# A change to a kernel

A Trainium2 kernel in raw Bass. Each change is traced through the code before it is run; then its result is given, and at the end why.

## The inputs

From the reference program:

~~~python
kernel_name = 'mk_xattn_ffn_d2_seqx_r4_6bf1f6'
~~~

The reference program's inputs, by name, type and shape:

~~~text
x: float32 [16, 128, 512]
ctx_2048: float32 [16, 128, 512]
L0_xattn_Wi: float32 [1536, 16]
L0_xattn_bi: float32 [16]
L0_xattn_Wf: float32 [1536, 16]
L0_xattn_bf: float32 [16]
L0_xattn_ln_scale: float32 [512]
L0_ffn_rms_weight: float32 [512]
L0_ffn_router_w: float32 [512, 8]
L0_ffn_w_gate: float32 [8, 512, 256]
L0_ffn_w_up: float32 [8, 512, 256]
L0_ffn_w_down: float32 [8, 256, 512]
L0_ffn_sw_gate: float32 [512, 256]
L0_ffn_sw_up: float32 [512, 256]
L0_ffn_sw_down: float32 [256, 512]
L1_xattn_q_w: float32 [512, 2048]
L1_xattn_q_b: float32 [2048]
L1_xattn_k_w: float32 [512, 2048]
L1_xattn_k_b: float32 [2048]
L1_xattn_v_w: float32 [512, 2048]
L1_xattn_v_b: float32 [2048]
L1_xattn_ki_w: float32 [512, 2048]
L1_xattn_ki_b: float32 [2048]
L1_xattn_vi_w: float32 [512, 2048]
L1_xattn_vi_b: float32 [2048]
L1_xattn_o_w: float32 [2048, 512]
L1_xattn_o_b: float32 [512]
L1_xattn_nq_s: float32 [2048]
L1_xattn_nkt_s: float32 [2048]
L1_xattn_nki_s: float32 [2048]
L1_ffn_weight: float32 [512, 512]
L1_ffn_bias: float32 [512]
~~~

## The kernel

This version passes the check below. Parts that the changes do not touch are left out, as marked.

~~~python
from contextlib import ExitStack
import numpy as np
import concourse.bass as bass
from concourse import mybir
F32 = mybir.dt.float32
F32R = mybir.dt.float32r
BF16 = mybir.dt.bfloat16
U32 = mybir.dt.uint32
ALU = mybir.AluOpType
ACT = mybir.ActivationFunctionType
AX = mybir.AxisListType.X
P = 128
B, S, D = 16, 128, 512
T = B * S
C = D // P
GB = 4
G = B // GB
N = GB * S
H0, DH0 = 16, 32
E, F = 8, 256
FC = F // P
TILES = 2 * T // P + E - 1
H1, DH1 = 16, 128
INNER = H1 * DH1
FAR = 1e30
FIRST = 1
DEFERRED = [(2, G - 1), (3, G - 1)]
PARKED = 146144
TAIL = (1, G - 1)
TAIL_W, TAIL_V = 119328, 193568
WO, Q_AHEAD = 129760, 195296
# ... lines 32 to 38 stand in the diff
class Own:
    def __init__(self, eng, sem):
        self.eng, self.sem, self.base, self.done, self.i, self.per = eng, sem, 0, 0, 0, 0
    def enter(self, i, per):
        self.base, self.done, self.i, self.per = self.base + self.done, 0, i, per
    def leave(self, trips):
        assert self.done == self.per, (self.done, self.per)
        self.base, self.done, self.i, self.per = self.base + trips * self.per, 0, 0, 0
    def __call__(self, ins):
        ins.then_inc(self.sem, 1)
        self.done += 1
        self.eng.wait_ge(self.sem, self.i * self.per + (self.base + self.done))
class Phase:
    over = []
    def __init__(self, nc, name):
        self.nc, self.name, self.stack, self.sems = nc, name, ExitStack(), []
    def __enter__(self):
        self.stack.__enter__()
        return self
    def __exit__(self, *a):
        self.stack.__exit__(*a)
        Phase.over.append(self.sems)
    @classmethod
    def clear_over(cls, nc):
        for sems in cls.over:
            if sems:
                nc.clear_and_free_semaphores(sems)
        cls.over = []
    def sb(self, name, shape, dt=F32):
        return self.stack.enter_context(self.nc.sbuf_tensor(f"{self.name}_{name}", shape, dt))
    def sem(self, name):
# ... lines 70 to 77 left out
def three_passes(nc, out, lead_l, trail_l, lead_r, trail_r, first, last):
    nc.tensor.matmul(out, lead_l, lead_r, start=first, stop=False)
    nc.tensor.matmul(out, lead_l, trail_r, start=False, stop=False)
    return nc.tensor.matmul(out, trail_l, lead_r, start=False, stop=last)
# ... lines 82 to 120 left out
def values_and_gates(nc, K, M, A, E1, x_split, lead, trail, keep, a, v_dram, tail_dram, split_dram, xn_dram, ct_dram, g_dram):
    with Phase(nc, "values") as ph:
# ... lines 123 to 125 left out
        OF = [(q, g * GB + b) for q, g in FOURS for b in range(GB)]
        UNITS = len(OF)
        OPENS = [OF.index((q, 0)) for q in range(QUADS)] + [UNITS]
# ... lines 129 to 131 left out
        GATES = [20 + (UNITS - 13 - 20) // 3 * g for g in range(G)]
# ... lines 133 to 141 left out
        wl, wt = E1.split[:, :, 0], E1.split[:, :, 1]
# ... lines 143 to 176 left out
        ps = K.ps
# ... lines 178 to 180 left out
        def _(sp):
# ... lines 182 to 204 left out
            def load_g(k):
                sp.dma_start(A.gmax[:, k, :], g_dram[k * 2 * N:(k + 1) * 2 * N].partition_broadcast(P)
                             ).then_inc(A.g_ring[k], 16)
# ... lines 208 to 213 left out
            for u in range(UNITS):
# ... lines 215 to 250 left out
                for g in range(G):
                    if u == GATES[g] + 4:
# ... lines 253 to 255 left out
                        if g == G - 1:
                            for c in range(C):
                                sp.dma_start(A.kT[:, c, :], ct_dram[c, :, 0:N]).then_inc(A.kT_ring[c], 16)
                    if u == GATES[g] + 9:
# ... lines 260 to 262 left out
                        if g == 2:
                            sp.wait_ge(wt_done, QUADS * C)
                            sp.wait_ge(g_stored, 16)
                            load_g(2)
                            load_g(3)
                        if g == G - 1:
                            sp.wait_ge(xT_stored, 16 * G)
                            sp.wait_ge(x_product, G * C)
                            for c in range(2):
                                sp.dma_start(A.q[:, c, :], xn_dram[c, :, 0:N]).then_inc(A.q_ring[c], 16)
                            load_g(0)
                            load_g(1)
# ... lines 275 to 305 left out
        def _(act):
# ... lines 307 to 337 left out
            for u in range(GB, UNITS):
# ... lines 339 to 393 left out
        def _(dve):
# ... lines 395 to 454 left out
            for u in range(GB, UNITS):
# ... lines 456 to 493 left out
        def _(pe):
# ... lines 495 to 576 left out
            for u in range(GB, UNITS):
# ... lines 578 to 590 left out
def tail_unit(nc, ps, split, tail_w, b):
    rows = slice(b * S, (b + 1) * S)
    for c in range(C):
        ins = three_passes(nc, ps[:, TAIL_BANKS[b], :], split[:, 1, 0, c, rows], split[:, 1, 1, c, rows], tail_w[:, 0, c],
                           tail_w[:, 1, c], c == 0, c == C - 1)
    return ins
def heads_and_keys(nc, K, M, A, E1, tail_dram, tail_w, tail_v, ctx_dram, ln_scale, xn_dram, ct_dram, g_dram, split_dram, b_dram, k_dram, rk):
    PER = H0
    PAIRS = PER // 2
# ... lines 600 to 604 left out
    AHEAD = 5
    UNITS = PER * G
# ... lines 607 to 612 left out
    KEY_BANKS = (6, 7, 1)
# ... lines 614 to 620 left out
    with Phase(nc, "heads") as ph:
        sb, sem = ph.sb, ph.sem
        ctx, kT, q, gmax = A.ctx, A.kT, A.q, A.gmax
        loaded_ctx, g_ring, q_ring, kT_ring = A.loaded_ctx, A.g_ring, A.q_ring, A.kT_ring
# ... lines 625 to 643 left out
        split, raw, wl, wt = E1.split, A.raw, A.wl, A.wt
        loaded_w = sem("loaded_w")
        own_dve, own_pool, ctx1_done = sem("own_dve"), sem("own_pool"), sem("ctx1_done")
        qk, masked, dec_done, c_done, pv, h_done = (
            sem("qk"), sem("masked"), sem("dec_done"), sem("c_done"), sem("pv"), sem("h_done"))
# ... lines 649 to 654 left out
        product, key_done, ksq_done, total_done = sem("product"), sem("key_done"), sem("ksq_done"), sem("total_done")
        sums, rk_done = sem("sums"), sem("rk_done")
        csum_done, cmean_done, ht_done, quad_turned = sem("csum_done"), sem("cmean_done"), sem("ht_done"), sem("quad_turned")
        tail_loaded, tail_product, tail_kept = sem("tail_loaded"), sem("tail_product"), sem("tail_kept")
        held_act, held_pool, held_sp = sem("held_act"), sem("held_pool"), sem("held_sp")
        def after(g, n):
            if n < PER:
                return g, n
            return ((g + 1) % G if isinstance(g, int) else within(nc, (g + 1) & (G - 1), G - 1)), n - PER
# ... lines 664 to 667 left out
        def lagging(g, n, step):
            q, m = divmod(n, PER)
            if not isinstance(g, int) or 0 <= (g + q) * PER + m < UNITS:
                step(g + q, m)
        def keys_at(g, n, off, step, first):
            if first and n + off < PER:
# ... lines 674 to 682 left out
        early_agg, early_root, early_ms, early_rms = sem("early_agg"), sem("early_root"), sem("early_ms"), sem("early_rms")
        late_agg, late_root = sem("late_agg"), sem("late_root")
        cut_lead, cut_trail = sem("cut_lead"), sem("cut_trail")
        EARLY = (G - 1) * GB
        block = ph.block()
        ps = K.ps
        @block.sync
        def _(sp):
            def load_ctx(g, b):
                sp.dma_start(ctx[:, b, :], ctx_dram[bass.ds(g * GB + b, 1)].rearrange("b s d -> s (b d)")
                             ).then_inc(loaded_ctx, 16)
            def load_q(g, c):
                sp.dma_start(q[:, c % 2, :], xn_dram[c, :, bass.ds(g * N, N)]).then_inc(q_ring[c % 2], 16)
            def load_kT(g, c):
                sp.dma_start(kT[:, c, :], ct_dram[c, :, bass.ds(g * N, N)]).then_inc(kT_ring[c], 16)
            def load_g(g, k):
                sp.dma_start(gmax[:, k % 4, :], g_dram[bass.ds((g * PAIRS + k) * 2 * N, 2 * N)]
                             .partition_broadcast(P)).then_inc(g_ring[k % 4], 16)
            sp.dma_start(kbias[:], b_dram.rearrange("(h p) -> p h", p=P), allow_slow_non_contiguous=True
                         ).then_inc(kbias_loaded, 16)
            sp.dma_start(lnb[:], ln_scale.partition_broadcast(P)).then_inc(loaded_w, 16)
            def next_raw(g, m):
                u = unit_number(g, m)
                v = FORMED[u] if u in FORMED else u if u < 2 else 0
                if v % 2 and v // 2 + 2 < VISITS // 2:
                    sp.wait_ge(wt_done, v + 1)
                    A.load_raw(sp, (v // 2 + 2) % (PER // 2))
            def body(g, first, last=False):
                for n in range(PER):
                    if not first and not last and n == PER - 2 - LAG:
# ... lines 713 to 734 stand in the diff
                        load_ctx(1, n - 1)
                    if g + 2 < G and n == PER - GB:
                        sp.wait_ge(ctx1_done, g + 2)
                    if g + 2 < G and n >= PER - GB:
                        load_ctx(g + 2, n - PER + GB)
                    if first and LAG <= n < LAG + 2 * C:
                        A.load_split(sp, 1, n - LAG)
                    if n == LAG and last:
                        sp.wait_ge(A.v_stored, 16 * ((H1 // 4 * G - len(DEFERRED)) // 2))
                        for w, at in zip(E1.weights, (0, C * F, 2 * C * F)):
                            rows = w.shape[0] // P
                            sp.dma_start(E1.raw[:, at:at + rows * w.shape[-1]].rearrange("p (c f) -> p c f", c=rows),
                                         w.rearrange("(c p) f -> p c f", p=P)).then_inc(E1.loaded, 16)
                        sp.dma_start(E1.wcol[:], E1.rms.rearrange("(c p) -> p c", p=P), allow_slow_non_contiguous=True
                                     ).then_inc(E1.small_loaded, 16)
                        sp.dma_start(E1.rw[:], E1.router.rearrange("(c p) e -> p c e", p=P)).then_inc(E1.small_loaded, 16)
                    keys_at(g, n, 1, next_raw, first)
            sp.wait_ge(qk, 4)
            load_q(0, 2)
            body(0, True)
            for g in range(1, G - 1):
                body(g, False)
            body(G - 1, False, True)
# ... lines 758 to 772 stand in the diff
            sp.wait_ge(E1.small_loaded, 32)
            for k in range(2):
                sp.wait_ge(raw_loaded[k], 16 * (VISITS // 4))
        def piece(t, b):
            return t[:, b * H0:(b + 1) * H0]
        @block.gpsimd
        def _(pool):
            pool.sem_inc(norm_done, FIRST)
            pool.sem_inc(res_done, FIRST)
            own = Own(pool, own_pool)
            own(nc.gpsimd.memset(ctx1[:, :, :, :, LAST_E:], 1.0))
            def mask(g, n):
                h = n % PER
                pool.wait_ge(g_ring[h // 2 % 4], (g * (PAIRS // 4) + n // 8 + 1) * 16)
                ph.hold(pool, held_pool)
                t = gmax[:, h // 2 % 4, h % 2 * N:(h % 2 + 1) * N].rearrange("p (b s) -> p b s", b=GB)
                nc.gpsimd.affine_select(out=t, in_=t, compare_op=ALU.is_ge, fill=FAR, base=0,
                                        pattern=[[0, GB], [1, S]], channel_multiplier=-1).then_inc(masked, 1)
            def value(g, count, b):
                if b == 0:
                    pool.wait_ge(cmean_done, count + 1)
                    if g > 1:
                        pool.wait_ge(pv, (count - 1) * QUADS)
                ins = nc.gpsimd.tensor_tensor(ctx1[:, half(g), b, :, 0:LAST_E],
                                              ctx[:, b, :].rearrange("p (h e) -> p h e", e=DH0)[:, :, 0:LAST_E],
                                              piece(cmean, b).unsqueeze(2).broadcast_to([P, H0, LAST_E]), ALU.subtract)
                if b == GB - 1:
                    ins.then_inc(ctx1_done, 1)
            def scale(g, b):
                if b == 0:
                    pool.wait_ge(fac_done, g + 1)
                    ph.hold(pool, held_pool)
                ins = nc.gpsimd.tensor_tensor(piece(sq, b), piece(raw_heads(g), b),
                                              piece(small[:, 5], b).unsqueeze(2).broadcast_to([P, H0, DH0]), ALU.mult)
                if b == GB - 1:
                    ins.then_inc(norm_done, 1)
            def weigh(g, b):
                if b == 0:
                    pool.wait_ge(norm_done, FIRST + g + 1)
                    ph.hold(pool, held_pool)
                out = piece(sq, b).rearrange("p h e -> p (h e)")
                ins = nc.gpsimd.tensor_tensor(out, out, lnb[:], ALU.mult)
                if b == GB - 1:
                    ins.then_inc(scale_done, 1)
            def add(g, b):
                if b == 0:
                    pool.wait_ge(scale_done, g + 1)
                    ph.hold(pool, held_pool)
                xg = K.x[:, bass.ds(g * GB + b, 1), :].rearrange("p a d -> p (a d)")
                ins = nc.gpsimd.tensor_tensor(xg, xg, piece(sq, b).rearrange("p h e -> p (h e)"), ALU.add)
                if b == GB - 1:
# ... lines 824 to 830 stand in the diff
                            value(g + 1, g + 1, b)
                    if not first:
                        for at, step in ((8, scale), (10, weigh), (12, add)):
                            if at <= n < at + 2:
                                step(g - 1, 2 * (n - at))
                                step(g - 1, 2 * (n - at) + 1)
            for n in range(2):
                mask(0, n)
            for b in range(GB):
                value(0, 0, b)
            for n in range(2, AHEAD):
                mask(0, n)
            pool.wait_ge(loaded_w, 16)
            body(0, True)
            for g in range(1, G):
                body(g, False)
            pool.wait_ge(E1.loaded, 48)
            pool.wait_ge(product, CLOSES[G - 2] + 1)
            parts = [slice(k * 512, (k + 1) * 512) for k in range(2 * C * F // 512)]
            for k, cols in enumerate(parts):
                nc.gpsimd.tensor_scalar(E1.gate_up[0][:, cols], E1.raw[:, cols], 1.0, None, ALU.mult).then_inc(cut_lead, 1)
                if k:
                    prev = parts[k - 1]
                    pool.wait_ge(cut_lead, k)
                    nc.gpsimd.tensor_tensor(E1.gate_up[1][:, prev], E1.raw[:, prev], E1.gate_up[0][:, prev].bitcast(F32),
                                            ALU.subtract).then_inc(cut_trail, 1)
            pool.wait_ge(cut_lead, len(parts))
            nc.gpsimd.tensor_tensor(E1.gate_up[1][:, parts[-1]], E1.raw[:, parts[-1]],
                                    E1.gate_up[0][:, parts[-1]].bitcast(F32), ALU.subtract).then_inc(cut_trail, 1)
            pool.wait_ge(cut_trail, len(parts))
            Phase.clear_over(nc)
        @block.scalar
        def _(act):
            nc.scalar.activation(K.scrap[:], K.ones[:, 0:1], ACT.Exp)
            def exp(g, n, first):
                act.wait_ge(masked, g * PER + n + 1)
                if not (first and n < 2):
                    act.wait_ge(c_done, g * PER + n - 1)
                ph.hold(act, held_act)
                g1, h = after(g, n)
                for b in range(GB):
                    ins = nc.scalar.activation(dec[:, n % 2, b], gmax[:, h // 2 % 4, h % 2 * N + b * S:h % 2 * N + (b + 1) * S],
                                               ACT.Exp, scale=-1.0,
                                               bias=M.nat[:, 0, bass.ds(g1, 1), b, h:h + 1].rearrange("p a h -> p (a h)"))
                ins.then_inc(dec_done, 1)
# ... lines 876 to 883 left out
                rows = slice(part * 2 * H0, (part + 1) * 2 * H0)
                nc.scalar.activation(sq[:, rows], raw_heads(g)[:, rows, :], ACT.Square).then_inc(sq_done, 1)
            def deviation(g):
                act.wait_ge(var_done, g + 1)
                nc.scalar.activation(small[:, 4], small[:, 3], ACT.Sqrt, bias=K.eps6[:, 0:1]).then_inc(std_done, 1)
            def weight_lead(g, m):
                u = unit_number(g, m)
                if u in FORMED:
                    v = FORMED[u]
                    act.wait_ge(product, LAST_OF[v - 2] + 1)
                    A.weight_lead(act, KEYS[FIRST_OF[v]][0], v // 4)
            def keep_key(g, m):
                u = unit_number(g, m)
                if isinstance(g, int) and u == 0:
                    act.wait_ge(kbias_loaded, 16)
                act.wait_ge(product, u + 1)
                if from_unit(g, m, 2):
                    act.wait_ge(key_stored[m % 2], (g * (PER // 2) + m // 2) * 16)
                ph.hold(act, held_act)
                h, of, _ = KEYS[u]
                nc.scalar.activation(key[:, m % 2, :], ps[:, KEY_BANKS[u % 3], :], ACT.Identity, bias=kbias[:, h:h + 1]
                                     ).then_inc(key_done, 1)
                if from_unit(g, m, 2):
                    act.wait_ge(total_done, u - 1)
                ph.hold(act, held_act)
                nc.scalar.activation(ksq[:, m % 2, :], ps[:, KEY_BANKS[u % 3], :], ACT.Square, bias=kbias[:, h:h + 1]
                                     ).then_inc(ksq_done, 1)
                act.wait_ge(key_done, u + 1)
                ph.hold(act, held_act)
                act.dma_start(k_dram[h, :, of * N:(of + 1) * N], key[:, m % 2, :]).then_inc(key_stored[m % 2], 16)
# ... lines 914 to 920 stand in the diff
                            row_sums(g - 1)
                        if n == 4 or n == 5:
                            square(g - 1, n - 4)
                        if n == 7:
                            deviation(g - 1)
            exp(0, 0, True)
            exp(0, 1, True)
            body(0, True)
            for g in range(1, G):
                body(g, False)
            last = G - 1
            for m in range(PER - LAG, PER + 1):
                if m < PER - LAG + 2:
                    weight_lead(last, m + 1)
                keep_key(last, m - 1)
                if m == PER - LAG:
                    row_sums(last)
                if m == PER - LAG + 1:
                    weight_lead(last, m + 2)
                    square(last, 0)
                    square(last, 1)
                    act.wait_ge(early_agg, 1)
                    nc.scalar.activation(K.rstd[:, 0:EARLY], K.mv[:, 0:EARLY, 1], ACT.Sqrt, bias=K.eps5[:, 0:1]
                                         ).then_inc(early_root, 1)
                if m == PER - LAG + 3:
                    deviation(last)
                if m == PER:
                    act.wait_ge(early_ms, 1)
                    nc.scalar.activation(msq[:], msq[:], ACT.Sqrt, bias=K.eps6[:, 0:1]).then_inc(early_rms, 1)
            def keep_tail(b):
                act.wait_ge(tail_product, b + 1)
                if b == 0:
# ... lines 953 to 966 stand in the diff
                act.wait_ge(key_stored[k], 16 * (UNITS // 2))
        @block.vector
        def _(dve):
            own = Own(dve, own_dve)
            def decayed(g, n, first):
                dve.wait_ge(qk, g * PER + n // 4 * 4 + 4)
                dve.wait_ge(dec_done, g * PER + n + 1)
                if not (first and n < RING):
                    dve.wait_ge(pv, g * QUADS + n // 4)
                nc.vector.scalar_tensor_tensor(cmat[:, n % RING].rearrange("p b s -> p (b s)"), ps[:, 2 + n % 4, :],
                                               DH0 ** -0.5, dec[:, n % 2].rearrange("p b s -> p (b s)"),
                                               ALU.mult, ALU.mult).then_inc(c_done, 1)
            def divisor(g):
                dve.wait_ge(abs_done, g + 1)
                own(nc.vector.tensor_tensor(small[:, 1], small[:, 0],
                                            M.nat[:, 1, bass.ds(g, 1)].rearrange("p a b h -> p (a b h)"), ALU.max))
                own(nc.vector.tensor_scalar(small[:, 1], small[:, 1], 1e-6, None, ALU.add))
                own(nc.vector.reciprocal(small[:, 1], small[:, 1]))
            def context_sum(g, b):
                if b == 0:
                    dve.wait_ge(loaded_ctx, (g + 1) * GB * 16)
                    if g:
                        dve.wait_ge(ctx1_done, g)
                nc.vector.tensor_reduce(piece(cmean, b), ctx[:, b, :].rearrange("p (h e) -> p h e", e=DH0), AX, ALU.add
                                        ).then_inc(csum_done, 1)
                if b == GB - 1:
                    dve.wait_ge(csum_done, (g + 1) * GB)
                    nc.vector.tensor_scalar(cmean[:], cmean[:], 1.0 / DH0, None, ALU.mult).then_inc(cmean_done, 1)
            def gather(g, c):
                dve.wait_ge(pv, g * QUADS + c + 1)
# ... lines 997 to 1008 left out
                if part:
                    own(ins)
                    nc.vector.tensor_scalar(raw_heads(g)[:, :, LAST_E], small[:, 2], -1.0, None, ALU.mult).then_inc(centred, 1)
            def variance(g, part):
                dve.wait_ge(sq_done, 2 * g + part + 1)
                rows = slice(part * 2 * H0, (part + 1) * 2 * H0)
                ins = nc.vector.tensor_reduce(small[:, 3, rows], sq[:, rows], AX, ALU.add)
                if part:
                    own(ins)
                    own(nc.vector.scalar_tensor_tensor(small[:, 3], small[:, 3], 1.0 / DH0, small[:, 1], ALU.mult, ALU.mult))
                    nc.vector.tensor_tensor(small[:, 3], small[:, 3], small[:, 1], ALU.mult).then_inc(var_done, 1)
            def factor(g):
                dve.wait_ge(std_done, g + 1)
                own(nc.vector.reciprocal(small[:, 4], small[:, 4]))
                nc.vector.tensor_tensor(small[:, 5], small[:, 4], small[:, 1], ALU.mult).then_inc(fac_done, 1)
            def weight_trail(g, m):
                u = unit_number(g, m)
                if u in FORMED:
                    v = FORMED[u]
                    A.weight_trail(dve, v, KEYS[FIRST_OF[v]][0])
            def add_square(g, m):
                dve.wait_ge(ksq_done, unit_number(g, m) + 1)
                u = unit_number(g, m)
                of = KEYS[u][1]
                t = total[:, of * N:(of + 1) * N]
                if u == OPENS[of]:
                    nc.vector.tensor_copy(t, ksq[:, m % 2, :]).then_inc(total_done, 1)
                else:
                    dve.wait_ge(total_done, unit_number(g, m))
                    nc.vector.tensor_tensor(t, t, ksq[:, m % 2, :], ALU.add).then_inc(total_done, 1)
            def body(g, first):
# ... lines 1040 to 1046 stand in the diff
                        elif not first:
                            quad(g - 1, QUADS - 1)
                    at = n - (7 if first else 3)
                    if g + 1 < G and at in (0, 1):
                        context_sum(g + 1, 2 * at)
                        context_sum(g + 1, 2 * at + 1)
                    keys_at(g, n, 1, weight_trail, first)
                    keys_at(g, n, -1, add_square, first)
                    if not first:
                        if n == 1:
                            divisor(g - 1)
                        if n == 1 or n == 2:
                            close(g - 1, n - 1)
                        if n == 5 or n == 6:
                            variance(g - 1, n - 5)
                        if n == 7:
                            factor(g - 1)
                        if n >= PER - GB // 2:
                            if n == PER - GB // 2:
                                dve.wait_ge(res_done, FIRST + g)
                            for b in range(2):
                                row_stats.batch((g - 1) * GB + 2 * (n - PER + GB // 2) + b)
            for b in range(GB):
                context_sum(0, b)
            decayed(0, 0, True)
            body(0, True)
            for g in range(1, G):
                body(g, False)
            last = G - 1
            def finish(m):
                if m + 1 < PER:
                    weight_trail(last, m + 1)
                add_square(last, m - 1)
            finish(PER - LAG)
            quad(last, QUADS - 1)
            divisor(last)
            finish(PER - LAG + 1)
            close(last, 0)
            close(last, 1)
            weight_trail(last, PER - LAG + 3)
# ... lines 1087 to 1090 left out
            variance(last, 0)
            add_square(last, PER - LAG + 1)
            variance(last, 1)
# ... lines 1094 to 1099 left out
            factor(last)
            dve.wait_ge(fac_done, G)
            for b in range(GB):
                r = slice(b * H0, (b + 1) * H0)
                ins = nc.vector.tensor_tensor(sq[:, r, :], raw_heads(last)[:, r, :],
# ... lines 1105 to 1109 left out
            xg = K.x[:, last * GB:, :]
            own(nc.vector.tensor_tensor(xg, xg, out, ALU.add))
            for b in range(last * GB, B):
# ... lines 1113 to 1117 left out
            for b in range(last * GB, B):
# ... lines 1119 to 1123 left out
        def _(pe):
            def scores(g, n, first):
                c = n // 4
                pe.wait_ge(kT_ring[c % C], (g + c // C + 1) * 16)
                pe.wait_ge(q_ring[c % 2], (g * (C // 2) + c // 2 + 1) * 16)
                if not (first and n < 4):
                    pe.wait_ge(c_done, g * PER + n)
                for b in range(GB):
                    for j in range(4):
                        r, s = slice(32 * j, 32 * j + 32), slice(b * S, (b + 1) * S)
                        ins = nc.tensor.matmul(ps[:, 2 + j, s], kT[r, c % C, s], q[r, c % 2, s], start=True, stop=True)
                        if b == GB - 1:
                            ins.then_inc(qk, 1)
            def outputs(g, c):
                if c == 0:
                    pe.wait_ge(ctx1_done, g + 1)
                if g or c:
                    pe.wait_ge(h_done, g * QUADS + c)
                pe.wait_ge(c_done, g * PER + 4 * c + 4)
                for b in range(GB):
                    for j in range(4):
                        ins = nc.tensor.matmul(ps[32 * j:32 * j + 32, 0, b * S:(b + 1) * S], ctx1[:, half(g), b, 4 * c + j, :],
                                               cmat[:, j, b, :], start=True, stop=True)
                ins.then_inc(pv, 1)
            def turn_heads(g, c):
                pe.wait_ge(ht_done, g * QUADS + c + 1)
                for b in range(GB):
                    ins = nc.tensor.transpose(ps[:, 0, b * P:(b + 1) * P], hT[:, b * S:(b + 1) * S], K.ident[:])
                ins.then_inc(quad_turned, 1)
            def keys(g, m):
                u = unit_number(g, m)
                h, of, v = KEYS[u]
                if u == OPENS[of]:
                    pe.wait_ge(split_loaded, (of + 1) * 2 * C * 16)
                pe.wait_ge(wt_done, v + 1)
                if u >= 3:
                    pe.wait_ge(ksq_done, u - 2)
                part = lambda k, c: split[:, of % 2, k, c, :]
                for c in range(C):
                    ins = three_passes(nc, ps[:, KEY_BANKS[u % 3], :], wl[:, v % 2, c, :], wt[:, v % 2, c, :], part(0, c),
                                       part(1, c), c == 0, c == C - 1)
                ins.then_inc(product, 1)
            def body(g, first):
# ... lines 1167 to 1173 stand in the diff
            scores(0, 0, True)
            body(0, True)
            for g in range(1, G):
                body(g, False)
            for m in range(PER - LAG, PER):
                keys(G - 1, m)
# ... lines 1180 to 1192 stand in the diff
    with Phase(nc, "mlstm") as ph:
        M, A = Gates(), Ahead()
        M.nat = ph.sb("nat", [P, 2, G, GB, H0])
        A.ctx, A.kT = ph.sb("ctx", [P, GB, D]), ph.sb("kT", [P, C, N])
        A.q, A.gmax = ph.sb("q", [P, 2, N]), ph.sb("gmax", [P, 4, 2 * N])
        A.out = E1.raw[:, 0:4 * GB * DH1].rearrange("p (k b d) -> p k b d", k=4, b=GB)
        A.v_stored = ph.sem("v_stored")
        A.loaded_ctx = ph.sem("loaded_ctx")
        A.g_ring = [ph.sem(f"g_ring{k}") for k in range(4)]
        A.q_ring = [ph.sem(f"q_ring{k}") for k in range(2)]
        A.kT_ring = [ph.sem(f"kT_ring{c}") for c in range(C)]
        A.raw = nc.alloc_sbuf_tensor_at("key_raw", [P, 2, C, 2 * P], F32, offset=KEY_RAW)
        A.wl = nc.alloc_sbuf_tensor_at("key_lead", [P, 2, C, P], F32R, offset=KEY_SPLIT)
        A.wt = nc.alloc_sbuf_tensor_at("key_trail", [P, 2, C, P], F32R, offset=KEY_SPLIT + 2 * C * P * 4)
        A.raw_loaded = [ph.sem("raw_loaded0"), ph.sem("raw_loaded1")]
        A.split_loaded, A.wl_done, A.wt_done = ph.sem("split_loaded"), ph.sem("wl_done"), ph.sem("wt_done")
        def load_raw(sp, pair):
            sp.dma_start(A.raw[:, pair % 2], a["L1_xattn_ki_w"][:, pair * 2 * P:(pair + 1) * 2 * P].rearrange(
                "(c p) n -> p c n", p=P)).then_inc(A.raw_loaded[pair % 2], 16)
        def load_split(sp, g, part):
            k, c = divmod(part, C)
            half = g % 2 if isinstance(g, int) else within(nc, g & 1, 1)
            sp.dma_start(E1.split[:, bass.ds(half, 1), k, c].rearrange("p a n -> p (a n)").bitcast(F32),
                         split_dram[k, c, :, bass.ds(g * N, N)]).then_inc(A.split_loaded, 16)
        def weight_lead(act, m, loads):
            act.wait_ge(A.raw_loaded[m // 2 % 2], (loads + 1) * 16)
            nc.scalar.activation(A.wl[:, m % 2], A.raw[:, m // 2 % 2, :, (m % 2) * P:(m % 2 + 1) * P], ACT.Copy
                                 ).then_inc(A.wl_done, 1)
        def weight_trail(dve, v, m):
            dve.wait_ge(A.wl_done, v + 1)
# ... lines 1223 to 1228 left out
        heads_and_keys(nc, K, M, A, E1, tail_dram, tail_w, tail_v, a["ctx_2048"], a["L0_xattn_ln_scale"], xn_dram, ct_dram, g_dram, split_dram,
# ... lines 1230 to 1237 left out
    both = sb("both", [P, B, E])
    number = sb("number", [P, B, E])
    tile_number = sb("tile_number", [P, TILES + 1, E])
    tile_size = sb("tile_size", [P, E, B])
    before = sb("before", [P, P])
# ... lines 1243 to 1337 left out
def first_ffn_operands(outer, inner, a):
# ... lines 1339 to 1342 left out
    E1.split = inner.sb("split", [P, 2, 2, C, N], F32R)
    E1.gate_up = [E1.split[:, 0, k].rearrange("p c n -> p (c n)") for k in range(2)]
# ... lines 1345 to 1349 left out
def turned_and_shared(nc, K, R, E1, tail_w, tail_v, v_dram, lead, trail, normal, logits, rows_dram, gate_up_dram, rk, rk_dram):
# ... lines 1351 to 1353 left out
    with Phase(nc, "shared") as ph:
        sb, sem = ph.sb, ph.sem
        wl, wt = E1.gate_up
        down_l, down_t = (E1.split[:, 1, 0].rearrange("p c n -> p (c n)")[:, k * FC * D:(k + 1) * FC * D] for k in range(2))
# ... lines 1358 to 1366 left out
        tail_product, tail_kept, tail_stored = sem("tail_product"), sem("tail_kept"), sem("tail_stored")
        zeros = E1.split[:, 1, 1, 0].bitcast(F32)
# ... lines 1369 to 1376 left out
        ps = K.ps
# ... lines 1378 to 1384 left out
        def _(sp):
            sp.dma_start(rk_dram.rearrange("(b s) -> s b", s=S), rk[:], allow_slow_non_contiguous=True
                         ).then_inc(rk_stored, 16)
            sp.wait_ge(tail_kept, GB - TAIL_IN_HEADS)
# ... lines 1389 to 1407 left out
        def _(pool):
            pool.wait_ge(tail_product, GB - TAIL_IN_HEADS)
            nc.gpsimd.memset(zeros, 0.0).then_inc(zeros_done, 1)
        @block.scalar
        def _(act):
# ... lines 1413 to 1431 left out
            first, rest = slice(0, 1), slice(1, C)
            for b in range(TAIL_IN_HEADS, GB):
                act.wait_ge(tail_product, b - TAIL_IN_HEADS + 1)
                nc.scalar.activation(tail_v[:, :, b, :], ps[:, TAIL_BANKS[b], :].rearrange("p (h e) -> p h e", h=4), ACT.Copy
# ... lines 1436 to 1438 left out
            for g in range(2, G):
                keep_across(g - 2)
                turned_rows(g, first)
# ... lines 1442 to 1540 left out
        def _(pe):
# ... lines 1542 to 1602 left out
            for b in range(TAIL_IN_HEADS, GB):
                tail_unit(nc, ps, E1.split, tail_w, b).then_inc(tail_product, 1)
            turn_rows(0, slice(0, C))
            pe.wait_ge(tail_kept, GB - TAIL_IN_HEADS)
# ... lines 1607 to 1620 left out
def routed_experts(nc, K, R, E1, rows_dram, hid_dram, y_dram, weights, parked, parked_raw, ct_dram, v_w):
# ... lines 1622 to 1627 left out
    with Phase(nc, "routed") as ph:
# ... lines 1629 to 1666 left out
        ps = K.ps
# ... lines 1668 to 1743 left out
        def _(pool):
# ... lines 1745 to 1778 left out
            last = slice((G - 1) * N, G * N)
            parts = [[ct_dram[c, :, last] for c in range(C)]]
# ... lines 1781 to 2033 left out
def queries(nc, K, R, A, L, parked, wo, q_ahead, prob, y_dram, w_dram, b_dram, q_dram, v_dram, rstd, tern_w, tern_dram):
    W2 = 2 * P
    FIRST_HEADS = 8
# ... lines 2037 to 2039 left out
    with Phase(nc, "queries") as ph:
# ... lines 2041 to 2074 left out
        kcol_done, kn_done, scores, row_done, max_done, exp_done, sum_done, prob_done = (
            sem("kcol_done"), sem("kn_done"), sem("scores"), sem("row_done"), sem("max_done"), sem("exp_done"),
# ... lines 2077 to 2082 left out
        ps = K.ps
# ... lines 2084 to 2090 left out
        UNITS = [(h, g) for g in range(G) for h in range(FIRST_HEADS)]
        UNITS += [(h, g) for h in range(FIRST_HEADS, H1 - 4) for g in range(G)]
        UNITS += [(h, g) for g in range(G) for h in range(H1 - 4, H1)]
        KN, SCORED, PEAKS, EXPS, DIVIDED = {54: 0, 55: 1}, {57: 0, 58: 1}, {58: 0, 59: 1}, {59: 0, 62: 1}, {62: 0}
        ROOTED = 56
        SUMMED = {len(UNITS) - 4 * (G - 1 - g) + 2: g for g in range(G - 1)}
        PAIRS = H1 // 2
        CUTS = {}
        for g in range(G - 1):
            through = max(u for u, (h, of) in enumerate(UNITS) if of == g) + 1
            CUTS[through], CUTS[through + 1] = (4 * g, 4 * g + 1), (4 * g + 2, 4 * g + 3)
        LAST = [max(u for u, (h, g) in enumerate(UNITS) if h // 2 == p) for p in range(PAIRS)]
# ... lines 2103 to 2106 left out
        def _(sp):
# ... lines 2108 to 2129 left out
            for u, (h, g) in enumerate(UNITS):
# ... lines 2131 to 2146 left out
                if u == 50:
                    sp.wait_ge(tern_stored, 16)
                    load_ahead(2)
                    sp.wait_ge(wt_done, 2 * PAIRS)
# ... lines 2151 to 2163 left out
        def _(pool):
# ... lines 2165 to 2172 left out
            for p in range(EARLY, PAIRS):
# ... lines 2174 to 2186 left out
        def _(act):
# ... lines 2188 to 2222 left out
            for u, (h, g) in enumerate(UNITS):
# ... lines 2224 to 2262 left out
        def _(dve):
# ... lines 2264 to 2303 left out
            def add_square(u):
                h, g = UNITS[u]
# ... lines 2306 to 2309 left out
                else:
                    dve.wait_ge(total_done, max(v for v in range(u) if UNITS[v][1] == g) + 1)
# ... lines 2312 to 2321 left out
            for u in range(len(UNITS)):
# ... lines 2323 to 2349 left out
                if u in PEAKS:
                    j = PEAKS[u]
                    dve.wait_ge(scores, j + 1)
# ... lines 2353 to 2386 left out
        def _(pe):
# ... lines 2388 to 2411 left out
            def group_sums(g):
                pe.wait_ge(total_done, max(v for v, unit in enumerate(UNITS) if unit[1] == g) + 1)
# ... lines 2414 to 2417 left out
            for u, (h, g) in enumerate(UNITS):
# ... lines 2419 to 2449 left out
                if u in SCORED:
# ... lines 2451 to 2456 left out
                    ins.then_inc(scores, 1)
# ... lines 2458 to 2474 left out
def attend_and_last(nc, K, A, L, wo, q_ahead, prob, q_dram, k_dram, v_dram, rq, rk_dram, tern_dram, out):
# ... lines 2476 to 2478 left out
    with Phase(nc, "attend") as ph:
# ... lines 2480 to 2497 left out
        q_ring = [sem(f"q_ring{j}") for j in range(4)]
# ... lines 2499 to 2504 left out
        kn_done, scores, max_done, exp_done, sum_done, prob_done = (
            sem("kn_done"), sem("scores"), sem("max_done"), sem("exp_done"), sem("sum_done"), sem("prob_done"))
# ... lines 2507 to 2536 left out
        ps = K.ps
        @block.sync
        def _(sp):
            def load_q(it, j):
                g, h = group(it), quad_of(it) * 4 + j
                sp.dma_start(q[:, j, :], q_dram[bass.ds(h, 1), :, bass.ds(g * N, N)].rearrange("h p t -> (h p) t")
                             ).then_inc(q_ring[j], 16)
# ... lines 2544 to 2555 left out
            def loads(it):
                for j in range(4):
# ... lines 2558 to 2561 left out
                    if not (isinstance(i, int) and i == 0):
                        sp.wait_ge(scores, (i - 1) * 4 + m + 1)
                        ph.hold(sp, held_sp)
                        load_q(i, m)
# ... lines 2566 to 2580 left out
            sp.wait_ge(scores, (IT - 2) * 4 + 4)
            load_q(IT - 1, 3)
# ... lines 2583 to 2587 left out
            sp.wait_ge(scores, IT * 4)
# ... lines 2589 to 2669 left out
        def _(dve):
            for first in (acc_done, ot_done,):
                dve.sem_inc(first, FIRST)
# ... lines 2673 to 2684 left out
            def peak(it, j):
                n = it * 4 + j
                dve.wait_ge(scores, n + 1)
# ... lines 2688 to 2779 left out
        def _(pe):
            pe.sem_inc(final, FIRST)
            pe.sem_inc(scores, OPENED)
            def n_before(it, j):
                return not isinstance(it, int) or it * 4 + j >= 2
            def score(it, j):
                if not (isinstance(it, int) and it == 0):
                    pe.wait_ge(q_ring[j], it * 16)
# ... lines 2788 to 2793 left out
                ins.then_inc(scores, 1)
# ... lines 2795 to 2881 left out
def two_layers(nc, a, out):
# ... lines 2883 to 2895 left out
    tail_w = nc.alloc_sbuf_tensor_at("tail_w", [P, 2, C, N], F32R, offset=TAIL_W)
# ... lines 2897 to 2902 left out
    with ExitStack() as stack:
# ... lines 2904 to 2910 left out
        K.ps = stack.enter_context(nc.psum_tensor("banks", [P, 8, 512], F32))
# ... lines 2912 to 2918 left out
        with Phase(nc, "of_ffn") as outer:
            with Phase(nc, "of_shared") as inner:
                E1 = first_ffn_operands(outer, inner, a)
                mlstm(nc, K, E1, x_split, a, tail_dram, tail_w, tail_v, v_dram, split_dram, ct_dram, k_dram, rk)
                with Phase(nc, "of_x1") as ph:
                    lead, trail = operands(ph)
                    normal, logits = ph.sb("normal", [P, B, D]), ph.sb("logits", [P, B, E])
                    turned_and_shared(nc, K, R, E1, tail_w, tail_v, v_dram, lead, trail, normal, logits, rows_dram, routed_weights, rk, rk_dram)
# ... lines 2927 to 2958 left out
~~~

## The check

Each version is built for the chip and then run in the instruction-level simulator with its race detector on. The run must end, and the outputs must be finite and agree with the reference within bounds. A version can fail by a data race, a semaphore race, a deadlock, NaN or inf, wrong values, a read of memory that it has not written, or a refusal by the build. The simulator fills memory that was never written with NaN and refuses most reads of bytes that still belong to an earlier tile.

## Change 1, to the kernel above

~~~diff
--- before.py
+++ after.py
@@ -32,7 +32,7 @@
 PROB = Q_AHEAD + 4 * N * 4
 X_LEAD, X_TRAIL = 115232, 59712
 KEY_RAW, KEY_SPLIT = 160288, 195104
-TAIL_BANKS = [0, 1, 3, 7]
+TAIL_BANKS = [0, 3, 1, 7]
 TAIL_IN_HEADS = 3
 LAST_LATE = []
 LATE_BANKS = [2, 3, 0, 1]
@@ -713,22 +713,20 @@
                         sp.wait_ge(product, CLOSES[g - 1] + 1)
                         for part in range(2 * C):
                             A.load_split(sp, g + 1, part)
-                    if n % 2 == 0:
+                    if n % 2 == 0 and (n // 2 < PAIRS - 4 or not last):
                         k = n // 2
                         sp.wait_ge(dec_done, g * PER + n + 2)
                         ph.hold(sp, held_sp)
-                        load_g(g if k < PAIRS - 4 else after(g, PER)[0], (k + 4) % PAIRS)
-                    if n % 4 == 2:
+                        load_g(g if k < PAIRS - 4 else g + 1, (k + 4) % PAIRS)
+                    if n % 4 == 2 and (n < 4 or not last):
                         c = n // 4
                         sp.wait_ge(qk, g * PER + n + 6)
                         ph.hold(sp, held_sp)
-                        load_q(g if c == 0 else after(g, PER)[0], (c + 3) % C)
-                        load_kT(after(g, PER)[0], (c + 1) % C) if c < C - 1 else None
-                    if n == 0:
-                        if first:
-                            load_kT(1, 0)
-                        else:
-                            load_kT(after(g, PER)[0], 0)
+                        load_q(g if c == 0 else g + 1, (c + 3) % C)
+                        if c < C - 1 and not last:
+                            load_kT(g + 1, c + 1)
+                    if n == 0 and not last:
+                        load_kT(g + 1, 0)
                     if first and n == 1:
                         sp.wait_ge(ctx1_done, 1)
                     if first and 1 <= n <= GB:
@@ -758,15 +756,15 @@
             for m in range(PER - LAG + 1, PER):
                 next_raw(G - 1, m)
             for k in range(4):
-                sp.wait_ge(g_ring[k], 16 * (G * PAIRS // 4 + 1))
-            sp.wait_ge(masked, UNITS + AHEAD)
-            sp.wait_ge(dec_done, UNITS + 2)
+                sp.wait_ge(g_ring[k], 16 * (G * PAIRS // 4))
+            sp.wait_ge(masked, UNITS)
+            sp.wait_ge(dec_done, UNITS)
             for k in range(2):
                 sp.dma_start(tail_w[:, k].bitcast(F32), tail_dram[k].rearrange("c p n -> p c n")).then_inc(tail_loaded, 16)
             for k in range(2):
-                sp.wait_ge(q_ring[k], 16 * (G * C // 2 + 2 - k))
+                sp.wait_ge(q_ring[k], 16 * (G * C // 2))
             for c in range(C):
-                sp.wait_ge(kT_ring[c], 16 * (G + 1))
+                sp.wait_ge(kT_ring[c], 16 * G)
             sp.wait_ge(loaded_ctx, 16 * GB * G)
             sp.wait_ge(split_loaded, 2 * C * 16 * G)
             sp.wait_ge(loaded_w, 16)
@@ -824,7 +822,8 @@
                     ins.then_inc(res_done, 1)
             def body(g, first):
                 for n in range(PER):
-                    mask(g, n + AHEAD)
+                    if n + AHEAD < PER or g + 1 < G:
+                        mask(g, n + AHEAD)
                     at = n - (9 if first else 5)
                     if g + 1 < G and 0 <= at < 3:
                         for b in ((0,), (1, 2), (3,))[at]:
@@ -914,7 +913,8 @@
             def body(g, first):
                 for n in range(PER):
                     keys_at(g, n, 1, weight_lead, first)
-                    exp(g, n + 2, first)
+                    if n + 2 < PER or g + 1 < G:
+                        exp(g, n + 2, first)
                     keys_at(g, n, -1, keep_key, first)
                     if not first:
                         if n == 1:
@@ -953,14 +953,12 @@
                     act.wait_ge(wt_done, VISITS)
                 nc.scalar.activation(tail_v[:, :, b, :], ps[:, TAIL_BANKS[b], :].rearrange("p (h e) -> p h e", h=4), ACT.Copy
                                      ).then_inc(tail_kept, 1)
-            keep_tail(0)
+            for b in range(TAIL_IN_HEADS):
+                keep_tail(b)
             act.wait_ge(sums, 1)
             nc.scalar.activation(rk[:], ps[:, 2, 0:B], ACT.Sqrt, scale=1.0 / INNER, bias=K.eps6[:, 0:1]).then_inc(rk_done, 1)
-            keep_tail(1)
             act.wait_ge(late_agg, 1)
             nc.scalar.activation(K.rstd[:, EARLY:], K.mv[:, EARLY:, 1], ACT.Sqrt, bias=K.eps5[:, 0:1]).then_inc(late_root, 1)
-            for b in range(2, TAIL_IN_HEADS):
-                keep_tail(b)
             act.wait_ge(late_root, 1)
             act.wait_ge(tail_kept, TAIL_IN_HEADS)
             for k in range(2):
@@ -1040,7 +1038,8 @@
                 for n in range(PER):
                     if n % 4 == 3:
                         gather(g, n // 4)
-                    decayed(g, n + 1, first)
+                    if n + 1 < PER or g + 1 < G:
+                        decayed(g, n + 1, first)
                     if n % 4 == 0:
                         if n:
                             quad(g, n // 4 - 1)
@@ -1167,7 +1166,8 @@
                 for n in range(PER):
                     keys_at(g, n, 0, keys, first)
                     if n % 4 == 2:
-                        scores(g, n + 2, first)
+                        if n + 2 < PER or g + 1 < G:
+                            scores(g, n + 2, first)
                         outputs(g, n // 4)
                     if n % 4 == 3:
                         turn_heads(g, n // 4)
@@ -1180,13 +1180,15 @@
             pe.wait_ge(tail_loaded, 32)
             pe.wait_ge(h_done, G * QUADS)
             tail_unit(nc, ps, split, tail_w, 0).then_inc(tail_product, 1)
+            for b in range(1, TAIL_IN_HEADS):
+                if TAIL_BANKS[b] in KEY_BANKS:
+                    pe.wait_ge(ksq_done, UNITS)
+                tail_unit(nc, ps, split, tail_w, b).then_inc(tail_product, 1)
             pe.wait_ge(total_done, UNITS)
             for b in range(B):
                 ins = nc.tensor.matmul(ps[:, 2, b:b + 1], total[:, b * S:(b + 1) * S], K.ones[:, 0:1],
                                        start=True, stop=True)
             ins.then_inc(sums, 1)
-            for b in range(1, TAIL_IN_HEADS):
-                tail_unit(nc, ps, split, tail_w, b).then_inc(tail_product, 1)
 def mlstm(nc, K, E1, x_split, a, tail_dram, tail_w, tail_v, v_dram, split_dram, ct_dram, k_dram, rk):
     xn_dram = nc.dram_tensor("xn_turned", [C, P, T], F32).ap()
     g_dram = nc.dram_tensor("running_max", [H0 * T], F32).ap()
~~~

### Trace

1. Hunks in order.
- `TAIL_BANKS` goes from [0, 1, 3, 7] to [0, 3, 1, 7].
- SP body: `load_g`, `load_q` and `load_kT` lose their wrap-around loads when `last`; `after(g, PER)[0]` becomes `g + 1`.
- SP end: final counts on `g_ring`, `masked`, `dec_done`, `q_ring` and `kT_ring` drop.
- Pool: `mask` is skipped past the last unit.
- ACT: `exp` is skipped likewise; all three `keep_tail` calls move before the `sums` wait.
- DVE: `decayed` is skipped past the end.
- PE: `scores` is skipped past the end; tail units 1 and 2 move before the `sums` matmuls, with a `ksq_done` wait for banks in `KEY_BANKS`.

2. `g_ring` and `load_g`. PAIRS = 8 and G = 4. The values phase loads slots 0 to 3 once each. Bodies 0 to 2 issue k = 0..7, two per slot, six in all per slot. The last body issues k = 0..3, one per slot. Each slot sees 1 + 6 + 1 = 8 loads, so 128. SP waits for 16 * (4 * 8 // 4) = 128. The last consumer, `mask(3, 15)`, waits for (3*2 + 1 + 1) * 16 = 128. In the last body at n = 6 SP waits for `dec_done` at 48 + 8 = 56, within the 64 available. The counts agree.

3. `q_ring`. Group 0 c = 0 and 1 come from the values phase, and `load_q(0, 2)` comes before the body. Each full body loads (g, 3), then (g+1, 0), (g+1, 1), (g+1, 2). The last body loads only (3, 3), at n = 2, under `qk` >= 48 + 2 + 6 = 56. That count is reached by `scores(3, 4)`, which was the previous reader of slot 1. Each slot gets 8 loads, 128, which is `16 * (G * C // 2)`. For g = 2, n = 14 the wait is 32 + 20 = 52, reached by `scores(2, 16)`; that call still runs because g + 1 < G.

4. `kT_ring`. There is one load per c from the values phase, then groups 1, 2 and 3: c = 0 at n = 0, c = 1..3 at n = 2, 6, 10. That is 4 each, 64 = `16 * G`. Is kT column 0 free at n = 0? The preceding body's n = 14 waited for `qk` to include `scores(g, 0)`, and before body 0 stands `sp.wait_ge(qk, 4)`. At n = 2, 6 and 10 the `qk` wait covers quad c + 1, the reader of the column overwritten. Since g is a Python int here, `g + 1` equals the old modulo for g < 3, and all g = 3 loads with `g + 1` are guarded by `not last`.

5. Compute counters.
- `masked`: 5 before the bodies, 48 in three bodies, then n = 0..10 gives 11; total 64.
- `dec_done`: 2 + 48 + 14 = 64.
- `c_done`: 1 + 48 + 15 = 64.
- `qk`: 4 + 48 + 12 = 64, with the last call `scores(3, 12)` at n = 10.

Largest waits: `exp(3, 15)` needs `masked` 64 and `c_done` 62. `decayed(3, 15)` needs `qk` 48 + 12 + 4 = 64, `dec_done` 64 and `pv` 15. `outputs(3, 3)` needs `c_done` 64. `scores(3, 12)` needs `c_done` 60. In DVE's n = 14 trip `decayed(3, 15)` is issued before `gather(3, 3)` at n = 15, so nothing circular arises. `pv` 15 comes from `outputs(3, 2)` at PE's n = 10, after `scores(3, 12)`. No printed wait asks for more than 64. Waits in omitted lines cannot be judged.

6. Is `tail_w` loaded too early now? It spans 119328 to 135712, 16384 bytes, the size of `gmax`. The offsets `X_LEAD` 115232 and `TAIL_W` differ by 4096, the size of `q`, which suggests that `tail_w` lies exactly on `gmax`, though the base address is not printed. `gmax` has three users: the loads (`g_ring` 128), the selects (`masked` 64) and the exps (`dec_done` 64). All three are waited for before the DMA. Were it to reach `q` or `kT`, `dec_done` 64 implies `c_done` 62, and `decayed(3, 13)` waited for `qk` 64, so the scores have finished reading. What is weaker than before is cover for `dec` and `cmat`: the old count of 66 implied `c_done` 64. Those buffers belong to the heads phase, opened after `gmax`, and the size match leaves them outside.

7. PE tail unit 1 writes bank 3. The other user of bank 3 is `ps[:, 2 + j, s]`, read by `decayed` at n % 4 == 1, last at n = 13. PE has already waited for `c_done` 64 in `outputs(3, 3)`, so that read is over. No printed KEY_BANKS entry is 3. The `TAIL_BANKS[b] in KEY_BANKS` test is false here, and no wait is needed.

8. PE tail unit 2 writes bank 1, which is in (6, 7, 1). Key unit 62 (62 % 3 = 2) is the last in bank 1. ACT reads it twice, into `key` and into `ksq`. PE waits for `ksq_done` 64. ACT waited for `key_done` 63 within unit 62, before unit 63, so both reads are complete. The bank collision question closes at `pe.wait_ge(ksq_done, UNITS)`. Each tail chain starts with `c == 0` and the first pass has `start` set, so stale PSUM bits do not matter.

9. The `sums` matmuls write bank 2. Its last reader is `decayed(3, 12)`, again under `c_done` 64. Meanwhile ACT may read banks 0, 3 and 1; none is bank 2. Different banks may be used at once by the Trainium skill's PSUM page.

10. Deadlock around the tail? ACT performs `keep_key(last, 15)` before `keep_tail`, giving `ksq_done` 64. PE's three units need `tail_loaded`, `h_done` 16 and `ksq_done` 64, none of which comes from `keep_tail`. `h_done` comes from DVE's `quad(last, 3)`, and no printed DVE wait before it depends on the tail. ACT then waits for `sums`, which needs `total_done` 64 from DVE; DVE's printed work needs `std_done`, which ACT gave at m = PER - LAG + 3. `late_agg` is waited for after `rk_done`, as before. DVE lines 1087 to 1123 are partly omitted.

11. Are the `tail_v` writes for b = 1 and 2 too early? `tail_v` holds 8192 bytes from 193568. It overlaps `wl` and `wt` at 195104. PE's own key matmuls precede `tail_product` 1 in order, and ACT waits for `wt_done` at VISITS when b == 0. The 1536 bytes below 195104 receive b = 0, 1 and 2 at h = 0. Formerly b = 1 waited behind `sums` and b = 2 behind `late_agg`. A DVE buffer such as `small` there would be a hazard, yet b = 0 would already write its first 512 bytes without a `fac_done` wait. Allocation lines are omitted, so only that residue remains.

12. Later phase: the shared block uses only b = 3, still bank 7. ACT waits for `tail_kept` 3, and the three increments exist. Reading `split` half 1 is right for group 3, unchanged.

13. Weighing: every printed counter ends on its new constant, and the removed wrap-around work has no remaining printed consumer. The riskiest new access is tail unit 2 into bank 1, closed by `pe.wait_ge(ksq_done, UNITS)`. The earlier `tail_v` writes are the only unclosed doubt, and would show as a race. The forecast is a pass.

Verdict before the run: it passes the check (chance of passing: 87 in 100).

### Result

The version passed the check. It also gave the right result on a Trainium2 chip.

## Why change 1 passed

A near version failed with a data race:

~~~text
PsumBankConflict: PSUM bank conflict (core 0): Activation READ(banks) and the earlier PE WRITE(banks) both use PSUM bank 1, partitions 0-31, and nothing orders them: the earlier instruction is PE instruction #2209 and engine Activation is only synchronized with PE instructions through #2180.
Prior Instruction I-6237 :  PE Matmult out=[dt.float32@banks_set+512:[[4096, 128], [1, 512]]] in=[dt.float32r@tail_w_51_set+2560:[[4096, 128], [1, 512]], dt.float32r@of_shared_split_set+4736:[[8192, 128], [1, 128]]] start_tensor_calc=False stop_tensor_calc=False tile_size=(128, 128) tile_position=(0, 0) 
[cut]
~~~

From that version to this one:

~~~diff
--- before.py
+++ after.py
@@ -33,5 +33,5 @@
 X_LEAD, X_TRAIL = 115232, 59712
 KEY_RAW, KEY_SPLIT = 160288, 195104
-TAIL_BANKS = [0, 1, 3, 7]
+TAIL_BANKS = [0, 3, 1, 7]
 TAIL_IN_HEADS = 3
 LAST_LATE = []
@@ -1182,4 +1182,6 @@
             tail_unit(nc, ps, split, tail_w, 0).then_inc(tail_product, 1)
             for b in range(1, TAIL_IN_HEADS):
+                if TAIL_BANKS[b] in KEY_BANKS:
+                    pe.wait_ge(ksq_done, UNITS)
                 tail_unit(nc, ps, split, tail_w, b).then_inc(tail_product, 1)
             pe.wait_ge(total_done, UNITS)
~~~

The change moves tail units 1 and 2 ahead of `pe.wait_ge(total_done, UNITS)`. In the starting kernel that wait protected bank 1: `total_done` 64 needs `ksq_done` 64, so both ACT reads of the last keys were over. `KEY_BANKS = (6, 7, 1)` puts key unit 62 (62 % 3 = 2) in bank 1. `keys` for unit 63 waits only for `ksq_done` 61, which covers units 0 to 60, so PE may pass unit 63 while ACT still reads unit 62.

This version gives unit 1 bank 3, whose last score reader is covered by `c_done` 64 in `outputs(3, 3)`. Before unit 2 enters bank 1 stands `pe.wait_ge(ksq_done, UNITS)`.

The near version had neither. Its message shows the PE write at `banks_set+512`, bank 1, from `tail_w` offset 2560 (trailing half, c = 1) and split offset 4736 (half 1, lead, c = 1, b = 1): tail unit 1. The Activation read is likely `keep_key` of unit 62; the message does not name it. The rule is in the message and on the PSUM page: two engines on one bank and quadrant must be ordered.

The dropped wrap-around work leaves no printed consumer: `qk`, `masked`, `dec_done` and `c_done` all end at 64.

The trace in hindsight. The forecast was right. Step 8 decided it, naming bank 1, unit 62 and the closing wait; step 7 closed bank 3. Recounting the ring totals (128, 128, 64), the four counters at 64, the byte sizes and the 1536-byte gap gives the same values. Step 1 is loose in one place: `keep_tail(0)` already stood before the `sums` wait, so only the calls for b = 1 and 2 moved. Steps 6 and 11 rested on allocations that are not printed, and step 10 partly on omitted DVE lines and the body of `quad`. The pass, together with the chip run, settles the `tail_v` doubt of step 11 and the deadlock question of step 10 for this version. For step 6, no reported conflict shows `tail_w` landing on live bytes.

To carry over. When matmuls move ahead of a wait in a kernel that rotates PSUM banks, list the last reader of each bank they write and find a wait that implies that read is over. Check the removed wait for what it implied about other engines' reads, not just for the data it names.
